# A change to a kernel

A Trainium2 kernel in raw Bass. Each change is traced through the code before it is run; then its result is given, and at the end why.

## The inputs

The reference program's inputs, by name, type and shape:

~~~text
x: float32 [32, 32, 256]
cond_2048: float32 [32, 256]
L0_cond_coupling: float32 [256, 256]
L0_cond_bias: float32 [256]
L0_ffn_router_w: float32 [256, 32]
L0_ffn_w_gate: float32 [32, 256, 96]
L0_ffn_w_up: float32 [32, 256, 96]
L0_ffn_w_down: float32 [32, 96, 256]
L0_ffn_ws_gate: float32 [256, 512]
L0_ffn_ws_up: float32 [256, 512]
L0_ffn_ws_down: float32 [512, 256]
~~~

## The kernel

This version passes the check below. Parts that the changes do not touch are left out, as marked.

~~~python
import concourse.bass as bass
from concourse import mybir
from contextlib import ExitStack
F32 = mybir.dt.float32
F16 = mybir.dt.float16
ALU = mybir.AluOpType
ACT = mybir.ActivationFunctionType
P = 128
B, T, H = 32, 32, 256
E, I, SI, TOPK = 32, 96, 512, 4
NH = H // P
SPC = P // B
NC = T // SPC
SW = NH * B
GT = 4
GC = GT * P
NG = (E * I + SI) // GC
NGR = E * I // GC
UW = 8 * I
NU = E // 8 + 1
NCONV = 3 * NH * NU
HID = NG * GC
STG = 4 * SPC
DT, EPS, ALPHA, BETA, CLAMP = 0.01, 0.08, 0.7, 0.8, 20.0
CQ = [DT / 2, DT / 2, DT, DT / 6]
CP = [v * EPS for v in CQ]
CPSUM = [DT / 6 * EPS * w for w in (1, 2, 2, 1)]
PSHIFT = ALPHA / BETA
WSCALE = 16.0
CSCALE = 1.0 / WSCALE / 16.0
LOW = -1.0e30
HIGH = 1.0e30
def build(nc, x, cond, coupling, bias, router_w, w_gate, w_up, w_down, ws_gate, ws_up, ws_down, out):
    ctx = ExitStack()
    with ctx:
        def sb(name, shape, dt=F32):
            return ctx.enter_context(nc.sbuf_tensor(name, shape, dt))
        def pb(name, shape, dt=F32):
            return ctx.enter_context(nc.psum_tensor(name, shape, dt))
        def sem(name):
            return ctx.enter_context(nc.semaphore(name))
        x_tok = sb("x_tok", [P, NC, H])
# ... lines 43 to 78 left out
        wg_hi = sb("wg_hi", [P, NH, HID], F16)
        wg_lo = sb("wg_lo", [P, NH, HID], F16)
        wu_hi = sb("wu_hi", [P, NH, HID], F16)
        wu_lo = sb("wu_lo", [P, NH, HID], F16)
        wd = sb("wd", [P, HID // P, 2, H], F16)
        silu = sb("silu", [P, 2, GC])
        hid = sb("hid", [P, 2, GC])
        hid_hi = sb("hid_hi", [P, 2, GC], F16)
        hid_lo = sb("hid_lo", [P, 2, GC], F16)
        hidT = sb("hidT", [P, NG, 2 * GT, P], F16)
        logit = sb("logit", [P, E + TOPK])
        top8 = sb("top8", [P, 8])
        half_max = sb("half_max", [P, 1])
        tz = sb("tz", [P, E])
        ez_den = sb("ez_den", [P, E])
        ez_rec = sb("ez_rec", [P, E])
        ez = sb("ez", [P, E])
        marked = sb("marked", [P, E + TOPK])
        ez_top = sb("ez_top", [P, E])
        ez_sum = sb("ez_sum", [P, 1])
        ez_inv = sb("ez_inv", [P, 1])
        comb = sb("comb", [P, E])
        part = sb("part", [P, H])
        res = sb("res", [P, NC, H])
        ps_gate = [pb(f"ps_gate{i}", [P, GC]) for i in range(2)]
        ps_up = [pb(f"ps_up{i}", [P, GC]) for i in range(2)]
        ps_hidT = pb("ps_hidT", [P, 2 * GT, P], F16)
        ps_out = pb("ps_out", [P, 2 * H])
        ps_scan = pb("ps_scan", [P, GC])
        ps_misc = pb("ps_misc", [P, GC])
# ... lines 109 to 111 left out
        x0_in, x_in = sem("x0_in"), sem("x_in")
# ... lines 113 to 127 left out
        gate_mm, up_mm, hidT_mm, down_mm = sem("gate_mm"), sem("up_mm"), sem("hidT_mm"), sem("down_mm")
        silu_ok, hid_ok, hhi_ok, hlo_ok, hidT_ok = (
            sem("silu_ok"), sem("hid_ok"), sem("hhi_ok"), sem("hlo_ok"), sem("hidT_ok"))
        logit_mm, logit_ok, half_ok, tz_ok = sem("logit_mm"), sem("logit_ok"), sem("half_ok"), sem("tz_ok")
        route_step = sem("route_step")
        part_ok, res_ok, out_sent = sem("part_ok"), sem("res_ok"), sem("out_sent")
        def first(c):
            return isinstance(c, int) and c == 0
        def arg(s, k):
            return q_new[:, :, (s - 1) % SPC, :] if k == 0 else y[:, k - 1, :, :]
        def pieces_for(g):
            return 3 * NH * min(NU, ((g + 1) * GC - 1) // UW + 1)
        def weight_piece(u, kind, n):
            width = UW if u < NU - 1 else SI
            if kind < 2:
                cols = slice(u * UW, u * UW + width)
                hi, lo = ((wg_hi, wg_lo), (wu_hi, wu_lo))[kind]
                return (stage_g, stage_u)[kind][:, u % 2, n, 0:width], hi[:, n, cols], lo[:, n, cols]
            half = width // P // NH
            tiles = slice(u * UW // P + n * half, u * UW // P + (n + 1) * half)
            return stage_d[:, u % 2, n * half:(n + 1) * half, :], wd[:, tiles, 0, :], wd[:, tiles, 1, :]
        PIECES_0 = [[i - 1] if i >= 1 else [] for i in range(STG + 1)]
        PIECES_1 = [[STG + i] if STG + i < NCONV else [] for i in range(STG + 1)]
        NO_PIECES = [[]] * (STG + 1)
        def ps_xT(c, n):
            bank = (ps_gate[1], ps_up[0], ps_up[1], ps_out)[c % 4]
            return bank[:, n * P:(n + 1) * P]
        def units_of(g):
            passes = range(3 * NH)
            return ([("gate", g, i, GC) for i in passes] + [("up", g, i, GC) for i in passes]
                    + [("turn", (g - 1) % NG, 0, 2 * GT * P)] + [("down", (g - 2) % NG, i, 3 * H) for i in range(GT)])
        UNITS = [u for g in range(NG) for u in units_of(g)]
        CYCLES = sum(u[3] for u in UNITS)
        UNIT_AT = [sum(u[3] for u in UNITS[:i]) * STG // CYCLES for i in range(len(UNITS))]
        OF_BEFORE = [(i < len(units_of(0)) and u[0] in ("turn", "down"))
                     or (i < 2 * len(units_of(0)) and u[0] == "down") for i, u in enumerate(UNITS)]
        def slot_of(kind, g):
            return max(at for u, at in zip(UNITS, UNIT_AT) if u[:2] == (kind, g)) + 1
        block = ctx.enter_context(nc.Block())
        @block.sync
        def _(sp):
            steps = x.rearrange("b (c s) h -> s b c h", s=SPC)
            sp.dma_start(cond_row[:, :], cond).then_inc(cond_in, 16)
            sp.dma_start(coup_row[:, :, :], coupling.rearrange("(n p) k -> p n k", p=P)).then_inc(coup_in, 16)
            sp.dma_start(bias_row[:, :], bias.rearrange("(n p) -> n p", p=P)).then_inc(bias_in, 16)
            for s in range(SPC):
                sp.dma_start(x_tok[s * B:(s + 1) * B, 0, :], steps[s, :, 0, :]).then_inc(x0_in, 16)
            for u in range(NU):
                if u >= 2:
                    sp.wait_ge(w_hi_ok, 3 * NH * (u - 1))
                    sp.wait_ge(w_lo_ok, 3 * NH * (u - 1))
                routed = u < NU - 1
                for kind, (dst, w, ws) in enumerate(((stage_g, w_gate, ws_gate), (stage_u, w_up, ws_up))):
                    for n in range(NH):
                        if routed:
                            sp.dma_start(dst[:, u % 2, n, :].rearrange("p (e i) -> p e i", i=I),
                                         w[8 * u:8 * u + 8, n * P:(n + 1) * P, :].rearrange("e p i -> p e i"))\
                                .then_inc(w_in[u][kind], 16)
                        else:
                            sp.dma_start(dst[:, u % 2, n, 0:SI], ws[n * P:(n + 1) * P, :]).then_inc(w_in[u][kind], 16)
                wd = w_down.rearrange("e i h -> (e i) h")[u * UW:(u + 1) * UW, :] if routed else ws_down
                tiles = wd.shape[0] // P
                sp.dma_start(stage_d[:, u % 2, 0:tiles, :], wd.rearrange("(t p) h -> p t h", p=P))\
                    .then_inc(w_in[u][2], 16)
                if u == 0:
                    for s in range(SPC):
                        sp.dma_start(x_tok[s * B:(s + 1) * B, 1:NC, :], steps[s, :, 1:NC, :]).then_inc(x_in, 16)
                    sp.dma_start(router[:, :, :], router_w.rearrange("(n p) e -> p n e", p=P)).then_inc(router_in, 16)
            outs = out.rearrange("b (c s) h -> c s b h", s=SPC)
            for c in range(NC):
                sp.wait_ge(res_ok, c + 1)
                for s in range(SPC):
                    sp.dma_start(outs[c, s], res[s * B:(s + 1) * B, c, :]).then_inc(out_sent, 16)
            sp.wait_ge(out_sent, 16 * NC * SPC)
        @block.gpsimd
        def _(pool):
            nc.gpsimd.memset(identf[:, :], 0.0).then_inc(zeroed, 1)
            nc.gpsimd.memset(ident16[:, :], 0.0).then_inc(zeroed, 1)
            pool.wait_ge(zeroed, 2)
            for m in (identf, ident16):
                nc.gpsimd.affine_select(out=m[:, :], in_=m[:, :], compare_op=ALU.not_equal, fill=1.0, base=0,
                                        pattern=[[-1, P]], channel_multiplier=1).then_inc(ident_ok, 1)
            def sums(c, s, k):
                n, done = c * STG + 4 * s + k, c * SPC + s
                add, sub = ALU.add, ALU.subtract
                tt = nc.gpsimd.tensor_tensor
                q, d = arg(s, 0), drive_now[:, :, s, :]
                def tanh_low():
                    pool.wait_ge(th_ok, n + 1)
                    tt(th_lo[:, :, :], th[:, :, :], th_hi[:, :, :], sub).then_inc(th_lo_ok, 1)
                pool.wait_ge(y_ok, n + 1)
                if k == 0:
                    if s == 0:
                        pool.wait_ge(drive_now_ok, c + 1)
                    tt(qd_half[:, :, :], q, d, add).then_inc(qd_ok, 1)
                    tanh_low()
                    pool.wait_ge(qd_ok, 2 * done + 1)
                    pool.wait_ge(p_ok, n + 1)
                    tt(qdp[:, 0, :, :], qd_half[:, :, :], pk[:, 0, :, :], sub).then_inc(qdp_pool, 1)
                    tt(qd_full[:, :, :], qd_half[:, :, :], d, add).then_inc(qd_ok, 1)
                    return
                if k == 1:
                    pool.wait_ge(p_ok, n + 1)
                    tt(qdp[:, 1, :, :], qd_half[:, :, :], pk[:, 1, :, :], sub).then_inc(qdp_pool, 1)
                    tanh_low()
                    tt(dq[:, 0, :, :], arg(s, k), q, sub).then_inc(dq_ok, 1)
                    pool.wait_ge(dq_ok, 3 * done + 1)
                    tt(dsum[:, 0, :, :], dq[:, 0, :, :], d, add).then_inc(dsum_ok, 1)
                    return
                tt(dq[:, k - 1, :, :], arg(s, k), q, sub).then_inc(dq_ok, 1)
                tanh_low()
                pool.wait_ge(dq_ok, 3 * done + k)
                for i in (1, 2) if k == 2 else (3,):
                    pool.wait_ge(dsum_ok, 4 * done + i)
                    tt(dsum[:, i, :, :], dsum[:, i - 1, :, :], dq[:, k - 1, :, :], add).then_inc(dsum_ok, 1)
            def q_low(c, s):
                n = c * SPC + s + 1
                pool.wait_ge(y_ok, 4 * n + 1)
                pool.wait_ge(qhi_ok, n)
                if s == 0 and not first(c):
                    pool.wait_ge(tok_ok, 2 * c)
                nc.gpsimd.tensor_tensor(q_lo[:, :, s, :], q_new[:, :, s, :], q_hi[:, :, s, :], ALU.subtract)\
                    .then_inc(qlo_ok, 1)
            def chunk(c):
                for s in range(SPC):
                    for k in range(4):
                        sums(c, s, k)
                        if k == 0 and s > 0:
                            q_low(c, s - 1)
                q_low(c, SPC - 1)
            nc.gpsimd.memset(logit[:, :], LOW).then_inc(consts_ok, 1)
            chunk(0)
            with pool.Fori(1, NC) as c:
                chunk(c)
        @block.scalar
        def _(act):
# ... lines 264 to 270 left out
            def drive_of(c):
                act.wait_ge(xT_mm, c + 1)
                for n in range(NH):
                    nc.scalar.activation(drive[:, c, n, :, :], ps_xT(c, n).rearrange("p (s b) -> p s b", b=B),
                                         ACT.Identity, scale=DT / 2, bias=bias_dt[:, n:n + 1]).then_inc(drive_ok, 1)
            def tanh(c, s, k):
                act.wait_ge(y_ok, c * STG + 4 * s + k + 1)
                nc.scalar.activation(th_hi[:, :, :], arg(s, k), ACT.Tanh).then_inc(th_hi_ok, 1)
                nc.scalar.activation(th[:, :, :], arg(s, k), ACT.Tanh).then_inc(th_ok, 1)
                nc.scalar.activation(sq[:, :, :], arg(s, k), ACT.Square).then_inc(sq_ok, 1)
            def q_high(c, s):
                act.wait_ge(y_ok, 4 * (c * SPC + s + 1) + 1)
                if s == 0 and not first(c):
                    act.wait_ge(tok_ok, 2 * c)
                nc.scalar.activation(q_hi[:, :, s, :], q_new[:, :, s, :], ACT.Copy).then_inc(qhi_ok, 1)
            def split_high(piece):
                u, kind, n = piece // (3 * NH), piece // NH % 3, piece % NH
                if n == 0:
                    act.wait_ge(w_in[u][kind], 16 if kind == 2 else 16 * NH)
                src, hi, _ = weight_piece(u, kind, n)
                nc.scalar.activation(hi, src, ACT.Copy, scale=WSCALE).then_inc(w_hi_ok, 1)
            def silu_of(f, g):
                act.wait_ge(gate_mm, NG * f + g + 1)
                if g >= 2:
                    act.wait_ge(hid_ok, NG * f + g - 1)
                elif not first(f):
                    act.wait_ge(hid_ok, NG * f)
                nc.scalar.activation(silu[:, g % 2, :], ps_gate[g % 2][:, :], ACT.Silu, scale=1 / WSCALE)\
                    .then_inc(silu_ok, 1)
            def hidden_high(f, g):
                act.wait_ge(hid_ok, NG * f + g + 1)
                if g >= 2:
                    act.wait_ge(hidT_mm, NG * f + g - 1)
                elif not first(f):
                    act.wait_ge(hidT_mm, NG * f)
                nc.scalar.activation(hid_hi[:, g % 2, :], hid[:, g % 2, :], ACT.Copy).then_inc(hhi_ok, 1)
            def hidden_turned(f, g):
                act.wait_ge(hidT_mm, NG * f + g + 1)
                if not first(f):
                    act.wait_ge(down_mm, NG * (f - 1) + g + 1)
                nc.scalar.activation(hidT[:, g, :, :], ps_hidT[:, :, :], ACT.Copy).then_inc(hidT_ok, 1)
            def route_tanh(f):
                act.wait_ge(half_ok, f + 1)
                nc.scalar.activation(tz[:, :], logit[:, 0:E], ACT.Tanh, scale=0.5, bias=half_max[:, 0:1])\
                    .then_inc(tz_ok, 1)
            def chunk(c, scan, ffn, pieces, before=True):
                for i in range(STG + 1):
                    s, k = i // 4, i % 4
                    if scan and i < STG:
                        tanh(c, s, k)
                    if scan and k == 0 and s > 0:
                        q_high(c, s - 1)
                    if ffn and i == 1:
                        route_tanh(c - 1)
                    for piece in pieces[i]:
                        split_high(piece)
                    if scan and not ffn and i % 2 == 0 and i // 2 + 1 < NC:
                        drive_of(i // 2 + 1)
                    for g in range(NG):
                        if ffn and slot_of("gate", g) == i:
                            silu_of(c - 1, g)
                        if ffn and slot_of("turn", g) == i and (g < NG - 1 or before):
                            hidden_turned(c - 1 if g < NG - 1 else c - 2, g)
                        if ffn and slot_of("up", g) == i:
                            hidden_high(c - 1, g)
            drive_of(0)
            chunk(0, True, False, PIECES_0)
            chunk(1, True, True, PIECES_1, before=False)
            with act.Fori(2, NC) as c:
                chunk(c, True, True, NO_PIECES)
            chunk(NC, False, True, NO_PIECES)
            hidden_turned(NC - 1, NG - 1)
        @block.vector
        def _(dve):
            stt, tt, ts = nc.vector.scalar_tensor_tensor, nc.vector.tensor_tensor, nc.vector.tensor_scalar
            dve.wait_ge(coup_hi_ok, 1)
            stt(out=coup_lo[:, :, :], in0=ps_gate[0][:, :].rearrange("p (n m) -> p n m", n=NH), scalar=WSCALE,
                in1=coup_hi[:, :, :], op0=ALU.mult, op1=ALU.subtract).then_inc(coup_lo_ok, 1)
            dve.wait_ge(cond_mm, 1)
            c0 = ps_coupled
            nc.vector.tensor_copy(q_new[:, :, SPC - 1, :], c0).then_inc(y_ok, 1)
            ts(pk[:, 0, :, :], c0, -PSHIFT, DT / 2, ALU.add, ALU.mult).then_inc(p_ok, 1)
            def before_coupling(c, s, k):
                n, done = c * STG + 4 * s + k, c * SPC + s
                yk, q = arg(s, k), arg(s, 0)
                dve.wait_ge(y_ok, n + 1)
                dve.wait_ge(p_ok, n + 1)
                stt(out=slope[:, :, :], in0=pk[:, k, :, :], scalar=-BETA * 2 / DT, in1=yk, op0=ALU.mult, op1=ALU.add)\
                    .then_inc(slope_ok, 1)
                if k >= 2:
                    if k == 2:
                        dve.wait_ge(qd_ok, 2 * done + 2)
                    stt(out=qdp[:, k, :, :], in0=pk[:, k, :, :], scalar=-CQ[k] * 2 / DT,
                        in1=qd_full[:, :, :] if k == 2 else q, op0=ALU.mult, op1=ALU.add).then_inc(qdp_ok, 1)
                dve.wait_ge(sq_ok, n + 1)
                stt(out=cubic[:, :, :], in0=sq[:, :, :], scalar=-3.0, in1=yk, op0=ALU.add, op1=ALU.mult)\
                    .then_inc(cubic_ok, 1)
                dve.wait_ge(slope_ok, n + 1)
                if k < 3:
                    stt(out=pk[:, k + 1, :, :], in0=slope[:, :, :], scalar=CP[k] * DT / 2, in1=pk[:, 0, :, :],
                        op0=ALU.mult, op1=ALU.add).then_inc(p_ok, 1)
                if k > 0:
                    dve.wait_ge(pacc_ok, 4 * done + k)
                stt(out=pacc[:, k, :, :], in0=slope[:, :, :], scalar=CPSUM[k] * DT / 2,
                    in1=pacc[:, k - 1, :, :] if k > 0 else pk[:, 0, :, :],
                    op0=ALU.mult, op1=ALU.add).then_inc(pacc_ok, 1)
                dve.wait_ge(cubic_ok, n + 1)
                if k < 2:
                    dve.wait_ge(qdp_pool, 2 * done + k + 1)
                else:
                    dve.wait_ge(qdp_ok, 2 * done + k - 1)
                stt(out=base[:, :, :], in0=cubic[:, :, :], scalar=-CQ[k] / 3, in1=qdp[:, k, :, :],
                    op0=ALU.mult, op1=ALU.add).then_inc(base_ok, 1)
                dve.wait_ge(base_ok, n + 1)
                if k == 3:
                    dve.wait_ge(dsum_ok, 4 * (done + 1))
                    stt(out=base3[:, :, :], in0=dsum[:, 3, :, :], scalar=1 / 3, in1=base[:, :, :],
                        op0=ALU.mult, op1=ALU.add).then_inc(base3_ok, 1)
                    dve.wait_ge(pacc_ok, 4 * (done + 1))
                    ts(pk[:, 0, :, :], pacc[:, 3, :, :], (CLAMP - PSHIFT) * DT / 2, (-CLAMP - PSHIFT) * DT / 2, ALU.min, ALU.max)\
                        .then_inc(p_ok, 1)
                    dve.wait_ge(base3_ok, done + 1)
            def after_coupling(c, s, k):
                n, done = c * STG + 4 * s + k, c * SPC + s
                dve.wait_ge(coupled, n + 1)
                if k < 3:
                    stt(out=y[:, k, :, :], in0=ps_coupled, scalar=CQ[k] / WSCALE, in1=base[:, :, :],
                        op0=ALU.mult, op1=ALU.add).then_inc(y_ok, 1)
                    return
                stt(out=q_raw[:, :, :], in0=ps_coupled, scalar=CQ[3] / WSCALE, in1=base3[:, :, :],
                    op0=ALU.mult, op1=ALU.add).then_inc(raw_ok, 1)
                dve.wait_ge(raw_ok, done + 1)
                if s == 0 and not first(c):
                    dve.wait_ge(logit_mm, c)
                ts(q_new[:, :, s, :], q_raw[:, :, :], CLAMP, -CLAMP, ALU.min, ALU.max).then_inc(y_ok, 1)
            def copy_chunk(c):
                if not first(c):
                    dve.wait_ge(up_mm, NG * c)
                dve.wait_ge(qhi_ok, SPC * (c + 1))
                nc.vector.tensor_copy(tok_hi[:, :, :], q_hi[:, :, :, :].rearrange("p n s b -> p n (s b)"))\
                    .then_inc(tok_ok, 1)
                dve.wait_ge(qlo_ok, SPC * (c + 1))
                nc.vector.tensor_copy(tok_lo[:, :, :], q_lo[:, :, :, :].rearrange("p n s b -> p n (s b)"))\
                    .then_inc(tok_ok, 1)
            def split_low(piece):
                u, kind, n = piece // (3 * NH), piece // NH % 3, piece % NH
                dve.wait_ge(w_hi_ok, piece + 1)
                src, hi, lo = weight_piece(u, kind, n)
                stt(out=lo, in0=src, scalar=WSCALE, in1=hi, op0=ALU.mult, op1=ALU.subtract).then_inc(w_lo_ok, 1)
            LINKS = 10
            def route_pick(f):
                r = LINKS * f
                dve.wait_ge(logit_mm, f + 1)
                if first(f):
                    dve.wait_ge(consts_ok, 1)
                nc.vector.tensor_copy(logit[:, 0:E], ps_logit).then_inc(route_step, 1)
                nc.vector.max(out=top8[:, :], in_=ps_logit).then_inc(route_step, 1)
                dve.wait_ge(route_step, r + 2)
                nc.vector.memset(top8[:, TOPK:8], LOW).then_inc(route_step, 1)
                dve.wait_ge(route_step, r + 3)
                ts(half_max[:, :], top8[:, 0:1], -0.5, None, ALU.mult).then_inc(half_ok, 1)
                nc.vector.match_replace(out=marked[:, :], in_to_replace=top8[:, :], in_values=logit[:, :],
                                        imm_value=HIGH).then_inc(route_step, 1)
            def route_weights(f):
                r = LINKS * f
                dve.wait_ge(tz_ok, f + 1)
                ts(ez_den[:, :], tz[:, :], -1.0, 1.0, ALU.mult, ALU.add).then_inc(route_step, 1)
                dve.wait_ge(route_step, r + 5)
                nc.vector.reciprocal(ez_rec[:, :], ez_den[:, :]).then_inc(route_step, 1)
                dve.wait_ge(route_step, r + 6)
                stt(out=ez[:, :], in0=tz[:, :], scalar=1.0, in1=ez_rec[:, :], op0=ALU.add, op1=ALU.mult)\
                    .then_inc(route_step, 1)
                dve.wait_ge(route_step, r + 7)
                stt(out=ez_top[:, :], in0=marked[:, 0:E], scalar=HIGH, in1=ez[:, :], op0=ALU.is_ge, op1=ALU.mult,
                    accum_out=ez_sum[:, :]).then_inc(route_step, 1)
                dve.wait_ge(route_step, r + 8)
                nc.vector.reciprocal(ez_inv[:, :], ez_sum[:, :]).then_inc(route_step, 1)
                dve.wait_ge(route_step, r + 9)
                ts(comb[:, :], ez_top[:, :], ez_inv[:, 0:1], CSCALE, ALU.mult, ALU.mult).then_inc(route_step, 1)
            def hidden(f, g):
                dve.wait_ge(silu_ok, NG * f + g + 1)
                dve.wait_ge(up_mm, NG * f + g + 1)
                if g == 0:
                    dve.wait_ge(route_step, LINKS * (f + 1))
                if g >= 2:
                    dve.wait_ge(hlo_ok, NG * f + g - 1)
                elif not first(f):
                    dve.wait_ge(hlo_ok, NG * f)
                unit, end = g * GC, (g + 1) * GC
                while unit < end:
                    e = unit // I
                    stop = min(end, (e + 1) * I if e < E else end)
                    a, b = unit - g * GC, stop - g * GC
                    last = stt(out=hid[:, g % 2, a:b], in0=ps_up[g % 2][:, a:b],
                               scalar=comb[:, e:e + 1] if e < E else CSCALE, in1=silu[:, g % 2, a:b],
                               op0=ALU.mult, op1=ALU.mult)
                    unit = stop
                last.then_inc(hid_ok, 1)
            def hidden_low(f, g):
                dve.wait_ge(hhi_ok, NG * f + g + 1)
                if g >= 2:
                    dve.wait_ge(hidT_mm, NG * f + g - 1)
                elif not first(f):
                    dve.wait_ge(hidT_mm, NG * f)
                tt(hid_lo[:, g % 2, :], hid[:, g % 2, :], hid_hi[:, g % 2, :], ALU.subtract).then_inc(hlo_ok, 1)
            def finish(f):
                dve.wait_ge(down_mm, NG * (f + 1))
                if first(f):
                    dve.wait_ge(x0_in, 16 * SPC)
                    dve.wait_ge(x_in, 16 * SPC)
                tt(part[:, :], ps_out[:, H:2 * H], x_tok[:, f, :], ALU.add).then_inc(part_ok, 1)
                dve.wait_ge(part_ok, f + 1)
                tt(res[:, f, :], ps_out[:, 0:H], part[:, :], ALU.add).then_inc(res_ok, 1)
            def chunk(c, scan, ffn, pieces, finish_before=True):
                if scan:
                    if isinstance(c, int):
                        dve.wait_ge(drive_ok, NH * (1 if c == 0 else NC))
                    if not first(c):
                        dve.wait_ge(dsum_ok, 4 * SPC * c)
                    nc.vector.tensor_copy(drive_now[:, :, :, :], drive[:, c, :, :, :]).then_inc(drive_now_ok, 1)
                for i in range(STG + 1):
                    s, k = i // 4, i % 4
                    if scan and i < STG:
                        before_coupling(c, s, k)
                    for piece in pieces[i]:
                        split_low(piece)
                    for g in range(NG):
                        if ffn and slot_of("up", g) == i:
                            hidden(c - 1, g)
                    if ffn and finish_before and i == slot_of("down", NG - 1):
                        finish(c - 2)
                    if scan and i < STG:
                        after_coupling(c, s, k)
                    for g in range(NG):
                        if ffn and slot_of("up", g) == i:
                            hidden_low(c - 1, g)
                    if ffn and i == 0:
                        route_pick(c - 1)
                    if ffn and i == 1:
                        route_weights(c - 1)
                if scan:
                    copy_chunk(c)
            chunk(0, True, False, PIECES_0)
            chunk(1, True, True, PIECES_1, finish_before=False)
            with dve.Fori(2, NC) as c:
                chunk(c, True, True, NO_PIECES)
            chunk(NC, False, True, NO_PIECES)
            finish(NC - 1)
        @block.tensor
        def _(pe):
            mm = nc.tensor.matmul
            def x_transposed(c):
                if c == 0:
                    pe.wait_ge(x0_in, 16 * SPC)
                elif c == 1:
                    pe.wait_ge(x_in, 16 * SPC)
                if c >= 4:
                    pe.wait_ge(drive_ok, NH * (c - 3))
                for n in range(NH):
                    last = nc.tensor.transpose(ps_xT(c, n), x_tok[:, c, n * P:(n + 1) * P], identf[:, :])
                last.then_inc(xT_mm, 1)
            def couple(c, s, k):
                n = c * STG + 4 * s + k
                pe.wait_ge(th_hi_ok, n + 1)
                for m in range(NH):
                    to = slice(m * P, (m + 1) * P)
                    acc = ps_scan[:, m * B:(m + 1) * B]
                    mm(acc, coup_hi[:, 0, to], th_hi[:, 0, :], start=True, stop=False)
                    mm(acc, coup_hi[:, 1, to], th_hi[:, 1, :], start=False, stop=False)
                    mm(acc, coup_lo[:, 0, to], th_hi[:, 0, :], start=False, stop=False)
                    mm(acc, coup_lo[:, 1, to], th_hi[:, 1, :], start=False, stop=False)
                    pe.wait_ge(th_lo_ok, n + 1)
                    mm(acc, coup_hi[:, 0, to], th_lo[:, 0, :], start=False, stop=False)
                    last = mm(acc, coup_hi[:, 1, to], th_lo[:, 1, :], start=False, stop=True)
                last.then_inc(coupled, 1)
# ... lines 546 to 549 left out
            def unit(f, kind, g, i, weights_new):
                n = NG * f + g
                if kind == "gate":
                    if i == 0:
                        if g == 0:
                            pe.wait_ge(tok_ok, 2 * (f + 1))
                        if weights_new:
                            pe.wait_ge(w_lo_ok, pieces_for(g))
                        if g >= 2:
                            pe.wait_ge(silu_ok, n - 1)
                        elif g == 0 and not first(f):
                            pe.wait_ge(silu_ok, n)
                    last = project(ps_gate[g % 2], wg_hi, wg_lo, g, i)
                    if i == 3 * NH - 1:
                        last.then_inc(gate_mm, 1)
                elif kind == "up":
                    if i == 0:
                        if g >= 2:
                            pe.wait_ge(hid_ok, n - 1)
                        elif g == 0 and not first(f):
                            pe.wait_ge(hid_ok, n)
                    last = project(ps_up[g % 2], wu_hi, wu_lo, g, i)
                    if i == 3 * NH - 1:
                        last.then_inc(up_mm, 1)
                elif kind == "turn":
                    pe.wait_ge(hlo_ok, n + 1)
                    if g > 0 or not first(f):
                        pe.wait_ge(hidT_ok, n)
                    for t in range(2 * GT):
                        src = (hid_hi, hid_lo)[t // GT][:, g % 2, t % GT * P:(t % GT + 1) * P]
                        last = nc.tensor.transpose(ps_hidT[:, t, :], src, ident16[:, :])
                    last.then_inc(hidT_mm, 1)
                else:
                    if i == 0:
                        pe.wait_ge(hidT_ok, n + 1)
                        if g == 0 and not first(f):
                            pe.wait_ge(res_ok, f)
                    tile, final = g * GT + i, g == NG - 1 and i == GT - 1
                    mm(ps_out[:, :], hidT[:, g, i, :], wd[:, tile, :, :].rearrange("p a h -> p (a h)"),
                       start=(g == 0 and i == 0), stop=False, skip_group_check=True)
                    last = mm(ps_out[:, H:2 * H], hidT[:, g, GT + i, :], wd[:, tile, 0, :],
                              start=False, stop=final, skip_group_check=True)
                    if i == GT - 1:
                        last.then_inc(down_mm, 1)
            def logits(f):
                for n in range(NH):
                    last = mm(ps_logit, q_new[:, n, :, :].rearrange("p s b -> p (s b)"), router[:, n, :],
                              start=(n == 0), stop=(n == NH - 1))
                last.then_inc(logit_mm, 1)
            def chunk(c, scan, ffn, weights_new=False, before=True):
                if ffn:
                    if weights_new:
                        pe.wait_ge(router_in, 16)
                        pe.wait_ge(drive_ok, NH * NC)
                    pe.wait_ge(y_ok, c * STG + 1)
                    logits(c - 1)
                for i in range(STG):
                    s, k = i // 4, i % 4
                    if scan:
                        couple(c, s, k)
                    if scan and not ffn and i % 2 == 0 and i // 2 + 1 < NC:
                        x_transposed(i // 2 + 1)
                    if ffn:
                        for (kind, g, j, _), at, of_before in zip(UNITS, UNIT_AT, OF_BEFORE):
                            if at == i and not of_before:
                                unit(c - 1, kind, g, j, weights_new)
                            elif at == i and before:
                                unit(c - 2, kind, g, j, False)
            pe.wait_ge(ident_ok, 2)
            pe.wait_ge(coup_in, 16)
            for n in range(NH):
                for m in range(NH):
                    last = nc.tensor.transpose(ps_gate[0][:, n * H + m * P:n * H + (m + 1) * P],
                                               coup_row[:, m, n * P:(n + 1) * P], identf[:, :])
            last.then_inc(coup_mm, 1)
            pe.wait_ge(cond_in, 16)
            for n in range(NH):
                last = nc.tensor.transpose(ps_scan[:, n * B:(n + 1) * B], cond_row[:, n * P:(n + 1) * P],
                                           identf[0:B, 0:B])
            last.then_inc(cond_mm, 1)
            pe.wait_ge(bias_in, 16)
            nc.tensor.transpose(ps_misc[:, 0:NH], bias_row[:, :], identf[0:NH, 0:NH]).then_inc(bias_mm, 1)
            x_transposed(0)
            pe.wait_ge(coup_lo_ok, 1)
            pe.wait_ge(p_ok, 1)
            chunk(0, True, False)
            chunk(1, True, True, weights_new=True, before=False)
            with pe.Fori(2, NC) as c:
                chunk(c, True, True)
            chunk(NC, False, True)
            unit(NC - 1, "turn", NG - 1, 0, False)
            for g in (NG - 2, NG - 1):
                for i in range(GT):
                    unit(NC - 1, "down", g, i, False)
_INS = ["x", "cond_2048", "L0_cond_coupling", "L0_cond_bias", "L0_ffn_router_w", "L0_ffn_w_gate", "L0_ffn_w_up",
        "L0_ffn_w_down", "L0_ffn_ws_gate", "L0_ffn_ws_up", "L0_ffn_ws_down"]
_OUTS = [((B, T, H), "float32")]
def kernel(**inputs):
    import numpy as _np
    import concourse.bacc as _bacc
# ... lines 650 to 653 left out
    for name in _INS:
        a = _np.ascontiguousarray(inputs[name])
        arrays[f"in_{name}_dram"] = a
        args.append(nc.dram_tensor(f"in_{name}_dram", a.shape, _mybir.dt.from_np(a.dtype), kind="ExternalInput").ap())
    for i, (shape, dtype) in enumerate(_OUTS):
        dt = _mybir.dt.from_np(_np.dtype(dtype))
        args.append(nc.dram_tensor(f"out_{i}_dram", shape, dt, kind="ExternalOutput").ap())
# ... lines 661 to 664 left out
~~~

## The check

Each version is built for the chip and then run in the instruction-level simulator with its race detector on. The run must end, and the outputs must be finite and agree with the reference within bounds. A version can fail by a data race, a semaphore race, a deadlock, NaN or inf, wrong values, a read of memory that it has not written, or a refusal by the build. The simulator fills memory that was never written with NaN and refuses most reads of bytes that still belong to an earlier tile.

## Change 1, to the kernel above

~~~diff
--- before.py
+++ after.py
@@ -82,9 +82,9 @@
         wu_lo = sb("wu_lo", [P, NH, HID], F16)
         wd = sb("wd", [P, HID // P, 2, H], F16)
         silu = sb("silu", [P, 2, GC])
-        hid = sb("hid", [P, 2, GC])
-        hid_hi = sb("hid_hi", [P, 2, GC], F16)
-        hid_lo = sb("hid_lo", [P, 2, GC], F16)
+        hid = sb("hid", [P, NG, GC])
+        hid_hi = sb("hid_hi", [P, NG, GC], F16)
+        hid_lo = sb("hid_lo", [P, NG, GC], F16)
         hidT = sb("hidT", [P, NG, 2 * GT, P], F16)
         logit = sb("logit", [P, E + TOPK])
         top8 = sb("top8", [P, 8])
@@ -99,7 +99,6 @@
         ez_inv = sb("ez_inv", [P, 1])
         comb = sb("comb", [P, E])
         part = sb("part", [P, H])
-        res = sb("res", [P, NC, H])
         ps_gate = [pb(f"ps_gate{i}", [P, GC]) for i in range(2)]
         ps_up = [pb(f"ps_up{i}", [P, GC]) for i in range(2)]
         ps_hidT = pb("ps_hidT", [P, 2 * GT, P], F16)
@@ -146,23 +145,69 @@
             half = width // P // NH
             tiles = slice(u * UW // P + n * half, u * UW // P + (n + 1) * half)
             return stage_d[:, u % 2, n * half:(n + 1) * half, :], wd[:, tiles, 0, :], wd[:, tiles, 1, :]
-        PIECES_0 = [[i - 1] if i >= 1 else [] for i in range(STG + 1)]
-        PIECES_1 = [[STG + i] if STG + i < NCONV else [] for i in range(STG + 1)]
-        NO_PIECES = [[]] * (STG + 1)
+        PIECES_0 = [[i] for i in range(STG)]
+        PIECES_1 = [[STG + i] if STG + i < NCONV else [] for i in range(STG)]
+        NO_PIECES = [[]] * STG
         def ps_xT(c, n):
             bank = (ps_gate[1], ps_up[0], ps_up[1], ps_out)[c % 4]
             return bank[:, n * P:(n + 1) * P]
-        def units_of(g):
-            passes = range(3 * NH)
-            return ([("gate", g, i, GC) for i in passes] + [("up", g, i, GC) for i in passes]
-                    + [("turn", (g - 1) % NG, 0, 2 * GT * P)] + [("down", (g - 2) % NG, i, 3 * H) for i in range(GT)])
-        UNITS = [u for g in range(NG) for u in units_of(g)]
-        CYCLES = sum(u[3] for u in UNITS)
-        UNIT_AT = [sum(u[3] for u in UNITS[:i]) * STG // CYCLES for i in range(len(UNITS))]
-        OF_BEFORE = [(i < len(units_of(0)) and u[0] in ("turn", "down"))
-                     or (i < 2 * len(units_of(0)) and u[0] == "down") for i, u in enumerate(UNITS)]
-        def slot_of(kind, g):
-            return max(at for u, at in zip(UNITS, UNIT_AT) if u[:2] == (kind, g)) + 1
+        TURN_LAG, DOWN_LAG = 3, 5
+        BLOCK = 3 * H * GT + 2 * 3 * NH * GC + 2 * GT * P
+        def slot_at(b, columns):
+            return (b * BLOCK + columns) * STG // (NG * BLOCK)
+        MATRIX = [[] for _ in range(2 * STG)]
+        for b in range(NG + DOWN_LAG):
+            cols = 0
+            for i in range(GT):
+                if b >= DOWN_LAG:
+                    MATRIX[slot_at(b, cols)].append(("down", b - DOWN_LAG, i))
+                cols += 3 * H
+            for i in range(3 * NH):
+                if b < NG:
+                    MATRIX[slot_at(b, cols)].append(("gate", b, i))
+                cols += GC
+            if TURN_LAG <= b < NG + TURN_LAG:
+                MATRIX[slot_at(b, cols)].append(("turn", b - TURN_LAG, 0))
+            cols += 2 * GT * P
+            for i in range(3 * NH):
+                if b < NG:
+                    MATRIX[slot_at(b, cols)].append(("up", b, i))
+                cols += GC
+        def after(kind, g):
+            return max(i for i, units in enumerate(MATRIX) if any(u[:2] == (kind, g) for u in units)) + 1
+        def segments(g):
+            out, unit, end = [], g * GC, (g + 1) * GC
+            while unit < end:
+                e = unit // I
+                stop = min(end, (e + 1) * I if e < E else unit + GC // 4)
+                out.append((e if e < E else None, unit - g * GC, stop - g * GC))
+                unit = stop
+            return out
+        VECTOR, SCALAR = ([[] for _ in range(2 * STG)] for _ in range(2))
+        vector_load, scalar_load = [0] * STG, [0] * STG
+        vector_load[1] = vector_load[2] = 400
+        VECTOR_ROOM, SCALAR_ROOM = 1180, 1060
+        def place(table, load, room, item, columns, slot):
+            while load[slot % STG] + columns > room:
+                slot += 1
+            load[slot % STG] += columns
+            table[slot].append(item)
+            return slot
+        at = after("down", NG - 1)
+        for j in range(2):
+            at = place(VECTOR, vector_load, VECTOR_ROOM, ("finish", 0, j), H + 60, at)
+        for g in range(NG):
+            at = place(SCALAR, scalar_load, SCALAR_ROOM, ("silu", g, 0), GC, after("gate", g))
+            at = max(at, after("up", g))
+            for j, (_, a, b) in enumerate(segments(g)):
+                at = place(VECTOR, vector_load, VECTOR_ROOM, ("product", g, j), b - a + 100, at)
+            at = place(SCALAR, scalar_load, SCALAR_ROOM, ("high", g, 0), GC, at + 1)
+            for j in range(2):
+                at = place(VECTOR, vector_load, VECTOR_ROOM, ("low", g, j), GC // 2 + 60, at + 1 - j)
+            assert at < min(i for i, u in enumerate(MATRIX) if ("turn", g, 0) in u) + 1, (g, at)
+            at = after("turn", g)
+            for j in range(2):
+                at = place(SCALAR, scalar_load, SCALAR_ROOM, ("turned", g, j), GC, at)
         block = ctx.enter_context(nc.Block())
         @block.sync
         def _(sp):
@@ -197,7 +242,7 @@
             for c in range(NC):
                 sp.wait_ge(res_ok, c + 1)
                 for s in range(SPC):
-                    sp.dma_start(outs[c, s], res[s * B:(s + 1) * B, c, :]).then_inc(out_sent, 16)
+                    sp.dma_start(outs[c, s], x_tok[s * B:(s + 1) * B, c, :]).then_inc(out_sent, 16)
             sp.wait_ge(out_sent, 16 * NC * SPC)
         @block.gpsimd
         def _(pool):
@@ -299,47 +344,50 @@
                     .then_inc(silu_ok, 1)
             def hidden_high(f, g):
                 act.wait_ge(hid_ok, NG * f + g + 1)
-                if g >= 2:
-                    act.wait_ge(hidT_mm, NG * f + g - 1)
-                elif not first(f):
-                    act.wait_ge(hidT_mm, NG * f)
-                nc.scalar.activation(hid_hi[:, g % 2, :], hid[:, g % 2, :], ACT.Copy).then_inc(hhi_ok, 1)
-            def hidden_turned(f, g):
+                nc.scalar.activation(hid_hi[:, g, :], hid[:, g, :], ACT.Copy).then_inc(hhi_ok, 1)
+            def hidden_turned(f, g, j):
                 act.wait_ge(hidT_mm, NG * f + g + 1)
-                if not first(f):
-                    act.wait_ge(down_mm, NG * (f - 1) + g + 1)
-                nc.scalar.activation(hidT[:, g, :, :], ps_hidT[:, :, :], ACT.Copy).then_inc(hidT_ok, 1)
+                half = slice(j * GT, (j + 1) * GT)
+                nc.scalar.activation(hidT[:, g, half, :], ps_hidT[:, half, :], ACT.Copy).then_inc(hidT_ok, 1)
             def route_tanh(f):
                 act.wait_ge(half_ok, f + 1)
                 nc.scalar.activation(tz[:, :], logit[:, 0:E], ACT.Tanh, scale=0.5, bias=half_max[:, 0:1])\
                     .then_inc(tz_ok, 1)
+            def ffn_work(f, items):
+                for kind, g, j in items:
+                    if kind == "silu":
+                        silu_of(f, g)
+                    elif kind == "high":
+                        hidden_high(f, g)
+                    else:
+                        hidden_turned(f, g, j)
             def chunk(c, scan, ffn, pieces, before=True):
-                for i in range(STG + 1):
+                for i in range(STG):
                     s, k = i // 4, i % 4
-                    if scan and i < STG:
+                    if scan:
                         tanh(c, s, k)
-                    if scan and k == 0 and s > 0:
-                        q_high(c, s - 1)
-                    if ffn and i == 1:
+                        if k == 0 and s > 0:
+                            q_high(c, s - 1)
+                    if ffn and i == 2:
                         route_tanh(c - 1)
                     for piece in pieces[i]:
                         split_high(piece)
-                    if scan and not ffn and i % 2 == 0 and i // 2 + 1 < NC:
-                        drive_of(i // 2 + 1)
-                    for g in range(NG):
-                        if ffn and slot_of("gate", g) == i:
-                            silu_of(c - 1, g)
-                        if ffn and slot_of("turn", g) == i and (g < NG - 1 or before):
-                            hidden_turned(c - 1 if g < NG - 1 else c - 2, g)
-                        if ffn and slot_of("up", g) == i:
-                            hidden_high(c - 1, g)
+                    if scan and not ffn and i > STG - NC:
+                        drive_of(i - (STG - NC))
+                    if ffn and before:
+                        ffn_work(c - 2, SCALAR[i + STG])
+                    if ffn:
+                        ffn_work(c - 1, SCALAR[i])
+                if scan:
+                    q_high(c, SPC - 1)
             drive_of(0)
             chunk(0, True, False, PIECES_0)
             chunk(1, True, True, PIECES_1, before=False)
             with act.Fori(2, NC) as c:
                 chunk(c, True, True, NO_PIECES)
             chunk(NC, False, True, NO_PIECES)
-            hidden_turned(NC - 1, NG - 1)
+            for i in range(STG, 2 * STG):
+                ffn_work(NC - 1, SCALAR[i])
         @block.vector
         def _(dve):
             stt, tt, ts = nc.vector.scalar_tensor_tensor, nc.vector.tensor_tensor, nc.vector.tensor_scalar
@@ -433,6 +481,8 @@
                                         imm_value=HIGH).then_inc(route_step, 1)
             def route_weights(f):
                 r = LINKS * f
+                if not first(f):
+                    dve.wait_ge(hid_ok, NG * f)
                 dve.wait_ge(tz_ok, f + 1)
                 ts(ez_den[:, :], tz[:, :], -1.0, 1.0, ALU.mult, ALU.add).then_inc(route_step, 1)
                 dve.wait_ge(route_step, r + 5)
@@ -447,75 +497,70 @@
                 nc.vector.reciprocal(ez_inv[:, :], ez_sum[:, :]).then_inc(route_step, 1)
                 dve.wait_ge(route_step, r + 9)
                 ts(comb[:, :], ez_top[:, :], ez_inv[:, 0:1], CSCALE, ALU.mult, ALU.mult).then_inc(route_step, 1)
-            def hidden(f, g):
-                dve.wait_ge(silu_ok, NG * f + g + 1)
-                dve.wait_ge(up_mm, NG * f + g + 1)
-                if g == 0:
-                    dve.wait_ge(route_step, LINKS * (f + 1))
-                if g >= 2:
-                    dve.wait_ge(hlo_ok, NG * f + g - 1)
-                elif not first(f):
-                    dve.wait_ge(hlo_ok, NG * f)
-                unit, end = g * GC, (g + 1) * GC
-                while unit < end:
-                    e = unit // I
-                    stop = min(end, (e + 1) * I if e < E else end)
-                    a, b = unit - g * GC, stop - g * GC
-                    last = stt(out=hid[:, g % 2, a:b], in0=ps_up[g % 2][:, a:b],
-                               scalar=comb[:, e:e + 1] if e < E else CSCALE, in1=silu[:, g % 2, a:b],
-                               op0=ALU.mult, op1=ALU.mult)
-                    unit = stop
-                last.then_inc(hid_ok, 1)
-            def hidden_low(f, g):
-                dve.wait_ge(hhi_ok, NG * f + g + 1)
-                if g >= 2:
-                    dve.wait_ge(hidT_mm, NG * f + g - 1)
-                elif not first(f):
-                    dve.wait_ge(hidT_mm, NG * f)
-                tt(hid_lo[:, g % 2, :], hid[:, g % 2, :], hid_hi[:, g % 2, :], ALU.subtract).then_inc(hlo_ok, 1)
-            def finish(f):
-                dve.wait_ge(down_mm, NG * (f + 1))
-                if first(f):
-                    dve.wait_ge(x0_in, 16 * SPC)
-                    dve.wait_ge(x_in, 16 * SPC)
-                tt(part[:, :], ps_out[:, H:2 * H], x_tok[:, f, :], ALU.add).then_inc(part_ok, 1)
-                dve.wait_ge(part_ok, f + 1)
-                tt(res[:, f, :], ps_out[:, 0:H], part[:, :], ALU.add).then_inc(res_ok, 1)
-            def chunk(c, scan, ffn, pieces, finish_before=True):
+            def hidden(f, g, j):
+                if j == 0:
+                    dve.wait_ge(silu_ok, NG * f + g + 1)
+                    dve.wait_ge(up_mm, NG * f + g + 1)
+                    if g == 0:
+                        dve.wait_ge(route_step, LINKS * (f + 1))
+                e, a, b = segments(g)[j]
+                last = stt(out=hid[:, g, a:b], in0=ps_up[g % 2][:, a:b],
+                           scalar=CSCALE if e is None else comb[:, e:e + 1], in1=silu[:, g % 2, a:b],
+                           op0=ALU.mult, op1=ALU.mult)
+                if j == len(segments(g)) - 1:
+                    last.then_inc(hid_ok, 1)
+            def hidden_low(f, g, j):
+                if j == 0:
+                    dve.wait_ge(hhi_ok, NG * f + g + 1)
+                half = slice(j * GC // 2, (j + 1) * GC // 2)
+                tt(hid_lo[:, g, half], hid[:, g, half], hid_hi[:, g, half], ALU.subtract).then_inc(hlo_ok, 1)
+            def finish(f, j):
+                if j == 0:
+                    dve.wait_ge(down_mm, NG * (f + 1))
+                    tt(part[:, :], ps_out[:, H:2 * H], x_tok[:, f, :], ALU.add).then_inc(part_ok, 1)
+                else:
+                    dve.wait_ge(part_ok, f + 1)
+                    tt(x_tok[:, f, :], ps_out[:, 0:H], part[:, :], ALU.add).then_inc(res_ok, 1)
+            def ffn_work(f, items):
+                for kind, g, j in items:
+                    if kind == "product":
+                        hidden(f, g, j)
+                    elif kind == "low":
+                        hidden_low(f, g, j)
+                    else:
+                        finish(f, j)
+            def chunk(c, scan, ffn, pieces, before=True):
                 if scan:
                     if isinstance(c, int):
                         dve.wait_ge(drive_ok, NH * (1 if c == 0 else NC))
                     if not first(c):
                         dve.wait_ge(dsum_ok, 4 * SPC * c)
                     nc.vector.tensor_copy(drive_now[:, :, :, :], drive[:, c, :, :, :]).then_inc(drive_now_ok, 1)
-                for i in range(STG + 1):
+                for i in range(STG):
                     s, k = i // 4, i % 4
-                    if scan and i < STG:
+                    if scan:
                         before_coupling(c, s, k)
                     for piece in pieces[i]:
                         split_low(piece)
-                    for g in range(NG):
-                        if ffn and slot_of("up", g) == i:
-                            hidden(c - 1, g)
-                    if ffn and finish_before and i == slot_of("down", NG - 1):
-                        finish(c - 2)
-                    if scan and i < STG:
+                    if ffn and before:
+                        ffn_work(c - 2, VECTOR[i + STG])
+                    if ffn:
+                        ffn_work(c - 1, VECTOR[i])
+                    if scan:
                         after_coupling(c, s, k)
-                    for g in range(NG):
-                        if ffn and slot_of("up", g) == i:
-                            hidden_low(c - 1, g)
-                    if ffn and i == 0:
+                    if ffn and i == 1:
                         route_pick(c - 1)
-                    if ffn and i == 1:
+                    if ffn and i == 2:
                         route_weights(c - 1)
                 if scan:
                     copy_chunk(c)
             chunk(0, True, False, PIECES_0)
-            chunk(1, True, True, PIECES_1, finish_before=False)
+            chunk(1, True, True, PIECES_1, before=False)
             with dve.Fori(2, NC) as c:
                 chunk(c, True, True, NO_PIECES)
             chunk(NC, False, True, NO_PIECES)
-            finish(NC - 1)
+            for i in range(STG, 2 * STG):
+                ffn_work(NC - 1, VECTOR[i])
         @block.tensor
         def _(pe):
             mm = nc.tensor.matmul
@@ -572,16 +617,16 @@
                     if i == 3 * NH - 1:
                         last.then_inc(up_mm, 1)
                 elif kind == "turn":
-                    pe.wait_ge(hlo_ok, n + 1)
+                    pe.wait_ge(hlo_ok, 2 * (n + 1))
                     if g > 0 or not first(f):
-                        pe.wait_ge(hidT_ok, n)
+                        pe.wait_ge(hidT_ok, 2 * n)
                     for t in range(2 * GT):
-                        src = (hid_hi, hid_lo)[t // GT][:, g % 2, t % GT * P:(t % GT + 1) * P]
+                        src = (hid_hi, hid_lo)[t // GT][:, g, t % GT * P:(t % GT + 1) * P]
                         last = nc.tensor.transpose(ps_hidT[:, t, :], src, ident16[:, :])
                     last.then_inc(hidT_mm, 1)
                 else:
                     if i == 0:
-                        pe.wait_ge(hidT_ok, n + 1)
+                        pe.wait_ge(hidT_ok, 2 * (n + 1))
                         if g == 0 and not first(f):
                             pe.wait_ge(res_ok, f)
                     tile, final = g * GT + i, g == NG - 1 and i == GT - 1
@@ -607,14 +652,14 @@
                     s, k = i // 4, i % 4
                     if scan:
                         couple(c, s, k)
-                    if scan and not ffn and i % 2 == 0 and i // 2 + 1 < NC:
-                        x_transposed(i // 2 + 1)
+                    if scan and not ffn and i > STG - NC:
+                        x_transposed(i - (STG - NC))
+                    if ffn and before:
+                        for kind, g, j in MATRIX[i + STG]:
+                            unit(c - 2, kind, g, j, False)
                     if ffn:
-                        for (kind, g, j, _), at, of_before in zip(UNITS, UNIT_AT, OF_BEFORE):
-                            if at == i and not of_before:
-                                unit(c - 1, kind, g, j, weights_new)
-                            elif at == i and before:
-                                unit(c - 2, kind, g, j, False)
+                        for kind, g, j in MATRIX[i]:
+                            unit(c - 1, kind, g, j, weights_new)
             pe.wait_ge(ident_ok, 2)
             pe.wait_ge(coup_in, 16)
             for n in range(NH):
@@ -637,10 +682,9 @@
             with pe.Fori(2, NC) as c:
                 chunk(c, True, True)
             chunk(NC, False, True)
-            unit(NC - 1, "turn", NG - 1, 0, False)
-            for g in (NG - 2, NG - 1):
-                for i in range(GT):
-                    unit(NC - 1, "down", g, i, False)
+            for i in range(STG, 2 * STG):
+                for kind, g, j in MATRIX[i]:
+                    unit(NC - 1, kind, g, j, False)
 _INS = ["x", "cond_2048", "L0_cond_coupling", "L0_cond_bias", "L0_ffn_router_w", "L0_ffn_w_gate", "L0_ffn_w_up",
         "L0_ffn_w_down", "L0_ffn_ws_gate", "L0_ffn_ws_up", "L0_ffn_ws_down"]
 _OUTS = [((B, T, H), "float32")]
~~~

### Trace

1. Hunks in order.
   - `hid`, `hid_hi` and `hid_lo` go from 2 slots to NG slots, and `res` is removed.
   - Piece lists drop to STG entries. New MATRIX, VECTOR and SCALAR tables with 2*STG rows replace `units_of` and `slot_of`.
   - Output DMAs read `x_tok`.
   - ACT: `hidden_high` loses its `hidT_mm` waits, and `hidden_turned` works in halves and loses its `down_mm` wait. `drive_of` moves to i=9..15, and the last `q_high` moves after the loop.
   - DVE: `route_weights` gains a `hid_ok` wait. Products, lows and finish are split into items. `hidden` loses its `hlo_ok` waits, `hidden_low` its `hidT_mm` waits, and `finish` its `x0_in`/`x_in` waits while writing `x_tok`. Routing moves to i=1 and 2.
   - PE: `hlo_ok` and `hidT_ok` thresholds double, and the order comes from MATRIX.

2. Space and constants. NG=7, STG=16, NC=8, BLOCK=10240, so a slot is 4480 columns. Per partition, `hid` grows 10240 B, each half copy 5120 B, and `res` frees 8192 B: net +12288 B. The large buffers (fp16 weights 86016, hidden buffers 47104 with `hidT` and `silu`, stages about 36864, `x_tok` 8192, drive about 8192) come to about 186 KB of roughly 213 KB. Some of the declarations are left out, so the total cannot be formed.

3. MATRIX by hand.
   - gate g starts in slots 0,2,5,7,9,12,14 and ends in 1,3,5,8,10,12,14.
   - up starts in 1,3,6,8,10,13,15 and ends in 2,4,6,9,11,13,15.
   - turn is in 8,10,12,15,17,19,21.
   - down starts in 11,13,16,18,20,22,25 and ends in 11,14,16,18,21,23,25. All are below 32.

4. Do `place` and its assert hold? `finish` takes 632 columns at slot 26 (i=10).

   | g | silu | product | high | low | turned |
   |---|---|---|---|---|---|
   | 0 | 2 | 3 | 4 | 5 | 9 |
   | 1 | 4 | 5-6 | 7 | 8 | 11 |
   | 2 | 6 | 7 | 8 | 9 | 13 |
   | 3 | 10 | 10-11 | 12 | 13 | 16 |
   | 4 | 12 | 12 | 14 | 15 | 18,19 |
   | 5 | 14 | 14 | 15 | 16 | 21 |
   | 6 | 15 | 16-17 | 19 | 20 | 22,23 |

   The low slots 5,8,9,13,15,16,20 are below turn+1 = 9,11,13,16,18,20,22. Each kind ascends in g, so the counting semaphores match their thresholds. No row passes 31.

5. Weight pieces. PIECES_0 gives 0..15; PIECES_1 gives 16..29 at i=0..13. `pieces_for` is 6,12,12,18,24,24,30. Gate 3 at slot 7 needs piece 17 (i=1), gate 4 at 9 needs 23 (i=7), gate 6 at 14 needs 29 (i=13). Staging u=4 waits for 18, met at i=1. A down follows its own gate, whose wait covers the same unit's `wd` pieces.

6. Can equal slots deadlock? Product 3 and silu 3 share slot 10. ACT's silu needs gate 3 (slot 8) and `hid_ok` for g=1 (slot 6), both earlier; DVE then proceeds. Turn 5 at 19 waits `hidT_ok` 2n, whose last half is ACT's slot 19 item, needing only turn 4 (17). Turn 6 and turned 5 share 21 similarly. Tanh precedes these on ACT, and couple precedes them on PE. Up 0 of the next f waits `hid_ok` at slot 1; DVE issues the final product segments at i=1 before `after_coupling`, needing silu 6 and up 6 from the previous chunk. No cycle arises.

7. Doubled counts. `hidden_low` and `hidden_turned` each increment twice per g. `pe.wait_ge(hlo_ok, 2 * (n + 1))` requires both halves; turn's `2 * n` requires every earlier turned half; down's `2 * (n + 1)` its own. For f=0, g=6: 14, 12, 14. Turned 6 finishes at 23, before the next f's turn 0 at 24.

8. `hid_hi` reuse without `hidT_mm`: could ACT overwrite while PE's old turn reads? `hidden_high(f,g)` waits `hid_ok`, whose product waited `up_mm` for (f,g). Old turn 6 is at i=5 and new up 6 at i=15; old turn 4 is at i=1 and new up 4 ends at i=11; g below 4 turned in the earlier chunk. The Trainium skill's TensorE page states matmuls complete in program order, and transposes are matmuls there, so `up_mm` covers the old turn. `hid_lo` follows through `hhi_ok`. For `hid`, DVE's old low waited on ACT's old `hhi_ok`, and the new product's `up_mm` wait covers that low, since PE's old turn waited `hlo_ok` before the new up.

9. `hidT` reuse without `down_mm`: turned(f,g) waits `hidT_mm`, and turn(f,g) lies after down(f-1,g) on PE: down 0 at -5 against turn 0 at 8, down 6 at 9 against turn 6 at 21. The same completion order covers the removed wait.

10. PSUM reuse. Gate g waits silu g-2: slots 2,4,6,10,12 against gates at 5,7,9,12,14. Up g waits product g-2: 3,6,7,11,12 against 6,8,10,13,15. Gate 1 and up 1 inherit g=0's wait for all of the previous f. `ps_out` is read after `down_mm` reaches 7(f+1), and down 0 waits `res_ok` f; finish is at i=10, the next down 0 at 11. Once the downs have begun, only that group's `start` clears bits in `ps_out`, so its sums survive.

11. `x_tok` and the lost input waits. DVE's first use is in chunk 2. In chunk 1 it waited `drive_ok` 16. Those drives waited `xT_mm`, and PE waited `x0_in` 64 and `x_in` 64 before transposing. Thus both the loads and the transposes precede finish. Part 1 waits `part_ok`, writes row f and increments `res_ok`, which the output DMA awaits. Nothing rewrites that row.

12. Drive relocation. PE transposes c=1..7 at i=9..15; ACT drains them in the same i. c=4 at i=12 waits `drive_ok` 2 from i=9; c=7 waits 8. The chunk 1 waits for 16 are satisfied.

13. Routing. `route_pick` at i=1 makes `half_ok`; ACT's tanh is at i=2; DVE's weights come at the end of i=2; product 0 is at 3. The added `hid_ok` NG*f was earned at i=1 by DVE itself. Increments are 4+6 = LINKS. The segment 6 scalar is `CSCALE`, so `comb` has no late reader.

14. Copies and tail. ACT runs silu 6 before the final `q_high`; that silu needs gate 6 (slot 14) and product 4 (slot 12), so `copy_chunk` gets `qhi_ok`. After chunk 8 all three engines run rows 16..31 with f=7: down ends at 25, finish runs at 26, `res_ok` reaches 8.

15. No failing access emerges. The riskiest is ACT's write of `hid_hi` without its old wait, closed by `dve.wait_ge(up_mm, NG * f + g + 1)` plus PE completion order. What remains is the uncounted space and left-out declarations. The forecast is a pass.

Verdict before the run: it passes the check (chance of passing: 88 in 100).

### Result

The version passed the check.

## Why change 1 passed

A near version deadlocked:

~~~text
DeadlockException: Deadlock detected!
simulate(): machine quiescent with 16 timeline(s) still parked — deadlock:
  Core 0: DVE waits for an instruction of its own.
  The program has branches, so an instruction said to be still to come may never run.
  Core 0: DVE is stuck at I-1962 (EventSemaphore, just before kernel.py:487): hid_ok (Sem161) is 6 and must be >= 7. DVE I-2003 (TensorScalarPtr, kernel.py:507) would add 1, but comes 22 instructions after this wait, on the same engine; 14 more instructions would add to it.
  Core 0: ACT is stuck at I-885 (Activation, kernel.py:343): hid_ok (Sem161) is 6 and must be >= 7. DVE I-2003 (TensorScalarPtr, kernel.py:507) would add 1, but comes 22 inst
~~~

From that version to this one:

~~~diff
--- before.py
+++ after.py
@@ -186,5 +186,5 @@
         VECTOR, SCALAR = ([[] for _ in range(2 * STG)] for _ in range(2))
         vector_load, scalar_load = [0] * STG, [0] * STG
-        vector_load[0] = vector_load[1] = 400
+        vector_load[1] = vector_load[2] = 400
         VECTOR_ROOM, SCALAR_ROOM = 1180, 1060
         def place(table, load, room, item, columns, slot):
@@ -369,5 +369,5 @@
                         if k == 0 and s > 0:
                             q_high(c, s - 1)
-                    if ffn and i == 1:
+                    if ffn and i == 2:
                         route_tanh(c - 1)
                     for piece in pieces[i]:
@@ -549,7 +549,7 @@
                     if scan:
                         after_coupling(c, s, k)
-                    if ffn and i == 0:
+                    if ffn and i == 1:
                         route_pick(c - 1)
-                    if ffn and i == 1:
+                    if ffn and i == 2:
                         route_weights(c - 1)
                 if scan:
~~~

The tightest place is the new wait in `route_weights`, `dve.wait_ge(hid_ok, NG * f)`. For chunk c it asks that the previous chunk's seventh product be finished, and DVE itself runs that product early in the same chunk through `ffn_work(c - 2, VECTOR[i + STG])`. A wait placed ahead of its own engine's increment never ends. This rule comes from the code and the message.

Here `vector_load[1] = vector_load[2] = 400`. Group 5's lows leave 632 columns in row 16. Two group 6 segments of 228 bring it to 1088, and the other two go to row 17, making 856. The increment therefore falls at i=1, and `if ffn and i == 2:` calls `route_weights` afterwards.

In the near version row 16 starts at 400, and the lows make it 1032, so no segment fits under 1180. Row 17 takes three (1084), and the fourth lands in row 18, at i=2. `route_weights` ran at i=1, before that segment. The message agrees: `hid_ok` is 6, must be 7, and the increment comes 22 instructions later on the same DVE. ACT's stuck `silu` activation needs the same increment. By the printed code, either the reservation or the later call alone would order this pair (not run).

On a chip. No chip run of this version is shown, and a pass in the simulator leaves that open.

The trace in hindsight. The forecast was right. Step 13 decided it, "earned at i=1 by DVE itself", resting on step 4's "16-17" for product 6, which recounts correctly. Step 12 is false in "c=4 at i=12 waits drive_ok 2 from i=9": the value 2 comes from `drive_of(0)`, called before `chunk(0, ...)`; i=9 runs `drive_of(1)` and brings the count to 4. The wait is still met. Step 2 left the space total open because some declarations are left out; the pass settles that the build accepted it.

To carry over. When a load-balancing table places the instruction that feeds a semaphore wait on the same in-order engine, compute the row of the last increment by hand and check that it is issued before the wait; a changed reservation can move one segment past it.
